# A change to a kernel

A Trainium2 kernel in raw Bass. Each change is traced through the code before it is run; then its result is given, and at the end why.

## The inputs

From the reference program:

~~~python
kernel_name = 'mk_seq_preln_d1_jaxref_r4_4f9719'
~~~

The reference program's inputs, by name, type and shape:

~~~text
L0_attn_x: float32 [8, 512, 256]
L0_attn_Wq: float32 [256, 256]
L0_attn_bq: float32 [256]
L0_attn_Wk: float32 [256, 256]
L0_attn_bk: float32 [256]
L0_attn_Wv: float32 [256, 256]
L0_attn_bv: float32 [256]
L0_attn_Wo: float32 [256, 256]
L0_attn_bo: float32 [256]
L0_ffn_gate_w: float32 [16, 256]
L0_ffn_Wg: float32 [16, 1024, 256]
L0_ffn_Wu: float32 [16, 1024, 256]
L0_ffn_Wd: float32 [16, 256, 1024]
L0_ffn_Sg: float32 [512, 256]
L0_ffn_Su: float32 [512, 256]
L0_ffn_Sd: float32 [256, 512]
~~~

## The kernel

This version passes the check below. Parts that the changes do not touch are left out, as marked.

~~~python
from contextlib import ExitStack
import numpy as np
import concourse.bass as bass
from concourse import mybir
F32 = mybir.dt.float32
F32R = mybir.dt.float32r
BF16 = mybir.dt.bfloat16
I32 = mybir.dt.int32
U32 = mybir.dt.uint32
ALU = mybir.AluOpType
ACT = mybir.ActivationFunctionType
AX = mybir.AxisListType.X
P = 128
B, S, D = 8, 512, 256
T = B * S
NH, DH = 16, 16
WIN = 64
KD = D // P
NT = S // P
E, I, IS = 16, 1024, 512
CAP = T * 2 // E
CT = CAP // P
KI, KS_ = I // P, IS // P
EPS = 1e-5
SCALE = DH ** -0.5
NEG = -1e30
HQ = 4
UB = NH // HQ
# ... lines 29 to 36 stand in the diff
def three(h_l, h_r, l_l, l_r):
    return ((h_l, h_r), (h_l, l_r), (l_l, h_r))
def wait_alone(eng, tally, sem, value):
    eng.wait_ge(sem, value)
    eng.sem_inc(tally[eng.engine], 1)
def build(nc, d):
    with ExitStack() as ctx:
        def sem(name):
            return ctx.enter_context(nc.semaphore(name))
        def scratch(name, shape):
# ... lines 47 to 61 stand in the diff
    with ExitStack() as ctx:
        def sb(name, shape, dt=F32):
            return ctx.enter_context(nc.sbuf_tensor(name, shape, dt))
        group = sb("group", [P, TT, E, CT], BF16)
        wparts = sb("wparts", [P, TT, E, 3], BF16)
        pm = sb("pm", [P, TT, E], BF16)
        with ExitStack() as inner:
            def sbi(name, shape, dt=F32):
                return inner.enter_context(nc.sbuf_tensor(name, shape, dt))
            probs = sbi("probs", [P, NT, B, E])
# ... lines 72 to 83 left out
                    sp.dma_start(before[:], d["before"]).then_inc(c_in, 16)
                    sp.wait_ge(c_in, 32)
            output(nc, d, sem, tally, ident, eps, x1, probs)
# ... lines 87 to 93 stand in the diff
        w32 = sb("wqkv", [P, 3, KD, D])
        w_hi = sb("wqkv_hi", [P, 3, KD, D], F32R)
# ... lines 96 to 105 left out
        qk = sb("qk", [P, 2, 4, KD, S], F32R)
        vx = sb("vx", [P, 2, NT, NH * VW])
# ... lines 108 to 113 left out
        ready = sem("p_ready")
# ... lines 115 to 128 left out
        out_s = [sem("p_out0"), sem("p_out1")]
        with nc.Block() as block:
            @block.sync
            def _(sp):
                sp.dma_start(ident[:], d["ident"]).then_inc(w_in, 16)
                sp.dma_start(bias[:, 0], d["bq"]).then_inc(w_in, 16)
                sp.dma_start(bias[:, 1], d["bk"]).then_inc(w_in, 16)
# ... lines 136 to 140 left out
                def step(i, h, more):
                    b = i * 2 + h
                    if more:
                        sp.wait_ge(xn_s, b + 1)
                        sp.dma_start(x[:, h], d["x"][b + 2]).then_inc(x_in[h], 16)
                    sp.wait_ge(qlo_s, b * 4 + 4)
                    sp.wait_ge(vev_s, b * 2 + 2)
                    sp.dma_start(d["qk"][b].rearrange("c (m p) q -> p c m q", p=P),
                                 qk[:, h].bitcast(F32)).then_inc(out_s[h], 16)
                    sp.dma_start(d["vx"][b].rearrange("(t p) n -> p t n", p=P), vx[:, h]).then_inc(out_s[h], 16)
# ... lines 151 to 155 left out
                for h in range(2):
                    sp.wait_ge(out_s[h], 32 * (B // 2))
            @block.gpsimd
# ... lines 159 to 164 stand in the diff
                act.activation(w_hi[:], w32[:], ACT.Copy).then_inc(whi, 1)
                act.wait_ge(ready, 2)
                def std_of(b):
                    act.wait_ge(mv_s, b * NT + NT)
                    act.activation(std[:], mv[:, :, 1], ACT.Sqrt, bias=eps[:, 0:1]).then_inc(std_s, 1)
                def hi_parts(b, h, first):
                    act.wait_ge(tr_s, b + 1)
                    act.activation(xt_hi[:, h], ps_t[:], ACT.Copy).then_inc(thi_s, 1)
                def qk_hi(b, h, first):
                    for n in range(4):
                        act.wait_ge(qk_s, b * 4 + (n + 1))
                        if n == 0 and not first:
                            act.wait_ge(out_s[h], b * 16 - 16 * h)
                        w, m = n // 2, n % 2
                        act.activation(qk[:, h, 2 * w, m], ps_qk[:, n], ACT.Identity,
                                       bias=bias[:, w, m:m + 1]).then_inc(qhi_s, 1)
                std_of(0)
                hi_parts(0, 0, True)
                def step(b, h, first, more):
                    if more:
                        std_of(b + 1)
                    qk_hi(b, h, first)
                    if more:
                        hi_parts(b + 1, 1 - h, False)
# ... lines 189 to 196 left out
            def _(dve):
                dve.wait_ge(whi, 1)
                dve.tensor_tensor(w_lo[:], w32[:], w_hi[:].bitcast(F32), ALU.subtract).then_inc(wlo, 1)
                def norm(i, h, b, first):
# ... lines 201 to 203 left out
                    for t in range(NT):
                        wait_alone(dve, tally, stat_s, b * NT + (t + 1))
                        dve.bn_aggr(mv[:, t], stats[:, t]).then_inc(mv_s, 1)
                    dve.wait_ge(std_s, b + 1)
                    dve.reciprocal(rstd[:], std[:]).then_inc(rstd_s, 1)
# ... lines 209 to 215 left out
                def lo_parts(b, h):
                    dve.wait_ge(thi_s, b + 1)
                    dve.tensor_tensor(xt_lo[:, h], ps_t[:], xt_hi[:, h].bitcast(F32),
                                      ALU.subtract).then_inc(tlo_s, 1)
                def qkv_parts(b, h, first):
                    for n in range(4):
                        w, m = n // 2, n % 2
                        dve.wait_ge(qhi_s, b * 4 + (n + 1))
                        dve.scalar_tensor_tensor(out=qk[:, h, 2 * w + 1, m], in0=ps_qk[:, n],
                                                 scalar=bias[:, w, m:m + 1], in1=qk[:, h, 2 * w, m].bitcast(F32),
                                                 op0=ALU.add, op1=ALU.subtract).then_inc(qlo_s, 1)
# ... lines 227 to 235 left out
                dve.wait_ge(ready, 2)
# ... lines 237 to 239 left out
                def step(i, b, h, more2, more1):
                    qkv_parts(b, h, False)
                    if more1:
                        lo_parts(b + 1, 1 - h)
                    if more2:
                        norm(i + 1, h, b + 2, False)
# ... lines 246 to 251 left out
            def _(pe):
# ... lines 253 to 289 left out
                def step(b, h, first, more):
                    q_and_k(b, h, first)
                    if more:
                        transposes(b + 1, 1 - h, False)
                    v(b, h, first)
                step(0, 0, True, True)
                step(1, 1, False, True)
                with pe.Fori(1, B // 2 - 1) as i:
                    step(i * 2, 0, False, True)
# ... lines 299 to 305 stand in the diff
        SL = UB
        ident16 = sb("ident16", [P, P], BF16)
# ... lines 308 to 321 stand in the diff
        ps_m = ctx.enter_context(nc.psum_tensor("ps_m", [P, S], F32))
        ps_o = ctx.enter_context(nc.psum_tensor("ps_o", [P, S], F32))
        c_in = sem("a_c_in")
        const = sem("a_const")
        qk_in = [sem(f"a_qk_in{s}") for s in range(SL)]
        v_in = [sem("a_v_in0"), sem("a_v_in1")]
        m_in = [sem(f"a_m_in{s}") for s in range(SL)]
# ... lines 329 to 332 left out
        mthi_s = sem("a_mthi")
        mtlo_s = sem("a_mtlo")
# ... lines 335 to 346 stand in the diff
                    body(b, t, True)
            for t in range(UB):
                body(B - 1, t, t < UB - 2)
        def after(b, t, n):
            return b + (t + n) // UB, (t + n) % UB
# ... lines 352 to 382 stand in the diff
                        dst = qs[M_ROW + c:M_ROW + c + 1, t].rearrange("o h (j q) -> o (h j) q", q=P)
# ... lines 384 to 403 stand in the diff
                def maxima(b, t):
                    for g in range(GJ):
                        j, a = g // 2, g % 2
                        dve.wait_ge(sc_s, b * (UB * GJ) + (t * GJ + g + 1))
                        w = W[j] + (j > 0)
                        if g == 0 and not (isinstance(b, int) and b == 0 and t < 2):
# ... lines 410 to 412 left out
                    dve.wait_ge(mx_s, b * (UB * GJ) + (t + 1) * GJ)
                    if not (isinstance(b, int) and b == 0 and t < 2):
                        dve.wait_ge(mtr_s, b * UB + (t - 1))
                    dve.tensor_scalar(nm[:, t % 2], mx[:, t % 2].rearrange("p h j -> p (h j)"), -1.0, None,
                                      ALU.mult).then_inc(neg_s, 1)
                def m_lo(b, t):
                    dve.wait_ge(mtr_s, b * UB + (t + 1))
                    if not (isinstance(b, int) and b == 0 and t < 2):
                        pb, pt_ = after(b, t, -2)
                        dve.wait_ge(m_in[pt_], pb * 32 + 32)
                    dve.tensor_copy(mt[:, t % 2, 0], ps_m[0:HQ * NT, 0:P]).then_inc(mthi_s, 1)
# ... lines 424 to 439 stand in the diff
                def body(b, t, more):
                    if more or t == UB - 2:
# ... lines 442 to 448 stand in the diff
                    for t in range(UB):
                        body(b, t, True)
                for t in range(UB):
# ... lines 452 to 470 stand in the diff
                    j, a = g // 2, g % 2
                    if g == 0:
                        pe.wait_ge(qk_in[t], b * 96 + 96)
                    if free:
                        pe.wait_ge(mx_s, b * (UB * GJ) + (t * GJ + g - 1))
# ... lines 476 to 482 stand in the diff
                        last = pe.matmul(out, q, ks[0:M_ROW, t, h, LO[j]:HI[j]], start=False, stop=True, skip_group_check=True)
                        if j > 0:
                            last = pe.matmul(ps_s[:, g % 2, c, W[j]:W[j] + 2], q, ks[0:M_ROW, t, h, 0:2],
                                             start=False, stop=True, skip_group_check=True)
                    last.then_inc(sc_s, 1)
                def st_job(b, t, n, free):
                    i, h = n // HQ, n % HQ
# ... lines 490 to 525 stand in the diff
                max_rows(0, 0)
                def body(b, t, more, first=False):
                    for g in range(GJ):
                        if more:
                            score_job(*after(b, t, 2), g, True)
                        for n in (2 * g, 2 * g + 1):
# ... lines 532 to 540 stand in the diff
                    for t in range(UB):
# ... lines 542 to 547 stand in the diff
            return ctx.enter_context(nc.sbuf_tensor(name, shape, dt))
        wo32 = sb("wo32", [P, KD, D])
        wo_hi = sb("wo_hi", [P, KD, D], F32R)
        wo_lo = sb("wo_lo", [P, KD, D], F32R)
        ga32 = sb("ga32", [P, KD, E])
        ga_hi = sb("ga_hi", [P, KD, E], F32R)
# ... lines 554 to 559 stand in the diff
        xb = sb("xb", [P, 2, NT, D])
        hn = sb("hn", [P, 2, NT, D])
        stats = sb("stats3", [P, NT, 6])
        mv = sb("mv3", [P, NT, 2])
# ... lines 564 to 574 stand in the diff
        w_in = sem("o_w_in")
        ot_in = [sem("o_ot_in0"), sem("o_ot_in1")]
# ... lines 577 to 579 left out
        othi_s = sem("o_othi")
        otlo_s = sem("o_otlo")
# ... lines 582 to 588 left out
        hn_s = sem("o_hn")
        tr_s = sem("o_tr")
# ... lines 591 to 616 stand in the diff
                    sp.dma_start(d["hn"].rearrange("(b t p) n -> b p t n", t=NT, p=P)[b], hn[:, h]).then_inc(out_s[h], 16)
                    sp.wait_ge(htlo_s, b + 1)
                    sp.dma_start(d["ht"][b], ht[:, h].bitcast(F32)).then_inc(out_s[h], 16)
                with sp.Fori(0, B // 2 - 1) as i:
# ... lines 621 to 624 left out
                for h in range(2):
                    sp.wait_ge(out_s[h], 32 * (B // 2))
            @block.gpsimd
            def _(pool):
                def step(i, h, first):
                    b = i * 2 + h
# ... lines 631 to 637 stand in the diff
                    pool.tensor_tensor(xb[:, h], x[:, h], bo[:].unsqueeze(1).to_broadcast([P, NT, D]), ALU.add).then_inc(xb_s, 1)
                pool.wait_ge(w_in, 48)
                step(0, 0, True)
                step(0, 1, True)
                with pool.Fori(1, B // 2) as i:
# ... lines 643 to 645 left out
            def _(act):
                act.wait_ge(w_in, 48)
# ... lines 648 to 657 stand in the diff
                def rest(b, h, first):
                    act.wait_ge(tr_s, b + 1)
# ... lines 660 to 667 stand in the diff
                def step(i, b, h, first, more2, more1):
                    if more2:
                        ot_parts(i + 1, b + 2, h, False)
                    if more1:
                        std_of(b + 1)
                    rest(b, h, first)
                step(0, 0, 0, True, True, True)
                step(0, 1, 1, True, True, True)
                with act.Fori(1, B // 2 - 1) as i:
                    step(i, i * 2, 0, False, True, True)
# ... lines 678 to 688 stand in the diff
                        dve.wait_ge(wo_s, b * 2 + (n + 1))
                        dve.tensor_tensor(x1[:, bass.ds(b * NT + 2 * n, 2), :], ps_w[:, n], xb[:, h, 2 * n:2 * n + 2],
                                          ALU.add).then_inc(x1_s, 1)
                    for t in range(NT):
                        if t % 2 == 0:
                            wait_alone(dve, tally, x1_s, b * 2 + (t // 2 + 1))
                        dve.bn_stats(stats[:, t], x1[:, b * NT + t, :]).then_inc(stat_s, 1)
                    for t in range(NT):
                        wait_alone(dve, tally, stat_s, b * NT + (t + 1))
                        dve.bn_aggr(mv[:, t], stats[:, t]).then_inc(mv_s, 1)
                    dve.wait_ge(std_s, b + 1)
                    dve.reciprocal(rstd[:], std[:]).then_inc(rstd_s, 1)
                    dve.wait_ge(rstd_s, b + 1)
                    if not first:
                        dve.wait_ge(out_s[h], b * 16 - 16 * h)
                        dve.wait_ge(tr_s, b - 1)
                    for t in range(NT):
                        last = dve.tensor_scalar(hn[:, h, t], x1[:, b * NT + t, :], mv[:, t, 0:1], rstd[:, t:t + 1],
                                                 ALU.subtract, ALU.mult)
                    last.then_inc(hn_s, 1)
# ... lines 709 to 736 stand in the diff
                    pe.wait_ge(otlo_s, b + 1)
                    for n in range(2):
                        if not first:
                            pe.wait_ge(x1_s, b * 2 + (n - 1))
                        for j in range(2):
                            ts = slice((2 * n + j) * P, (2 * n + j + 1) * P)
# ... lines 743 to 748 left out
                def transposes(b, h, first):
# ... lines 750 to 752 left out
                    for k in range(KD):
                        for t in range(NT):
                            last = pe.transpose(ps_t[:, k, t * P:(t + 1) * P], hn[:, h, t, k * P:(k + 1) * P], ident[:])
                    last.then_inc(tr_s, 1)
# ... lines 757 to 763 stand in the diff
                        for k in range(KD):
                            for l, r in three(ht[:, h, 0, k, ts], ga_hi[:, k], ht[:, h, 1, k, ts], ga_lo[:, k]):
                                last = pe.matmul(ps_g[:, t], l, r, start=m == 0, stop=m == 3 * KD - 1)
                                m += 1
                    last.then_inc(gate_s, 1)
                pe.wait_ge(wlo, 2)
                wo(0, 0, True)
                def step(b, h, first, more):
# ... lines 772 to 778 stand in the diff
                    step(i * 2, 0, False, True)
# ... lines 780 to 785 stand in the diff
            return ctx.enter_context(nc.sbuf_tensor(name, shape, dt))
        w_in32 = sb("sw32", [P, 2 * KD * IS + KS_ * D])
# ... lines 788 to 796 left out
        ge = sb("ge4", [P, 2, S])
# ... lines 798 to 829 left out
        out_s = [sem("s_out0"), sem("s_out1")]
        with nc.Block() as block:
            @block.sync
            def _(sp):
# ... lines 834 to 837 left out
                def step(b, h, more):
                    if more:
                        sp.wait_ge(gu_s, b * KS_ + KS_)
                        sp.dma_start(ht[:, h].bitcast(F32), d["ht"][b + 2]).then_inc(ht_in[h], 16)
                    sp.wait_ge(yev_s, b * NT + NT)
                    sp.dma_start(d["out"].rearrange("(b t p) n -> b p t n", t=NT, p=P)[b], ob[:, h]).then_inc(out_s[h], 16)
# ... lines 844 to 848 left out
                for h in range(2):
                    sp.wait_ge(out_s[h], 16 * (B // 2))
            @block.gpsimd
            def _(pool):
                with pool.Fori(0, B // 2) as i:
                    for h in range(2):
                        for m in range(KS_):
                            pool.wait_ge(hhi_s, i * (2 * KS_) + (h * KS_ + m + 1))
                            pool.tensor_tensor(h_lo[:, h, m], h32[:, m % 2], h_hi[:, h, m].bitcast(F32),
                                               ALU.subtract).then_inc(hlo_s, 1)
# ... lines 859 to 862 left out
                def step(b, h, first):
                    for m in range(KS_):
                        act.wait_ge(gu_s, b * KS_ + (m + 1))
                        if not (first and m < 2):
                            act.wait_ge(h_s, b * KS_ + (m - 1))
                        act.activation(ge[:, m % 2], ps_gu[:, m % 2, 0], ACT.Gelu).then_inc(gelu_s, 1)
                        act.wait_ge(h_s, b * KS_ + (m + 1))
                        if m == 0 and not first:
                            act.wait_ge(y_s, b * NT)
                        act.activation(h_hi[:, h, m], h32[:, m % 2], ACT.Copy).then_inc(hhi_s, 1)
# ... lines 873 to 961 left out
def rank(nc, d, sem, ident, probs, pe_, cur, blk, before, slot1, pm, jt, group, wparts):
    with ExitStack() as ctx:
        def sb(name, shape, dt=F32):
            return ctx.enter_context(nc.sbuf_tensor(name, shape, dt))
# ... lines 966 to 975 left out
        ge = sb("ge5", [P, CT, T // P * E])
# ... lines 977 to 983 left out
        with nc.Block() as block:
# ... lines 985 to 989 left out
            def _(dve):
                def done(ins):
# ... lines 992 to 1020 left out
                flat = slot1[:].rearrange("p t e -> p (t e)")
# ... lines 1022 to 1044 left out
def experts(nc, d, sem, tally, ident, pm, group, wparts):
# ... lines 1046 to 1048 left out
    with ExitStack() as ctx:
        def sb(name, shape, dt=F32):
            return ctx.enter_context(nc.sbuf_tensor(name, shape, dt))
# ... lines 1052 to 1073 left out
        ge = sb("ge6", [P, 2, CAP])
# ... lines 1075 to 1082 left out
        const = sem("e_const")
# ... lines 1084 to 1105 left out
        def loop(eng, body, peel_first=True):
            body(0, 0, True, True)
            body(1, 1, False, True)
            with eng.Fori(1, E // 2 - 1) as i:
                body(i * 2, 0, False, True)
                body(i * 2 + 1, 1, False, True)
            body(E - 2, 0, False, True)
            body(E - 1, 1, False, False)
        def steps_of(w):
            return -(-(w + 1) * KD * I // STEP)
        with nc.Block() as block:
            @block.sync
            def _(sp):
                sp.dma_start(iota32[:], d["iota"]).then_inc(c_in, 16)
                sp.dma_start(ids32[:], d["ids"]).then_inc(c_in, 16)
                def load(e, n):
                    sp.dma_start(w32[:, n * KD * I:(n + 1) * KD * I], d["We"][e, :, n * KD * I:(n + 1) * KD * I]).then_inc(w_in[n], 16)
# ... lines 1123 to 1132 left out
            def _(pool):
# ... lines 1134 to 1141 left out
                def body(e, s, first, more):
                    for m in range(KI):
                        pool.wait_ge(hhi_s, e * KI + (m + 1))
                        pool.tensor_tensor(h_lo[:, m], h32[:, m % 2], h_hi[:, m].bitcast(F32), ALU.subtract).then_inc(hlo_s, 1)
                        if m == 4 and more:
                            gather(e + 1, 1 - s)
                    for c in range(CT):
                        wait_alone(pool, tally, ys_s, e * CT + (c + 1))
                        if c == 0 and not first:
                            wait_alone(pool, tally, sc_s, e * (16 * CT))
                        pool.indirect_dma_start(d["out"], bass.IndirectOffsetOnAxis(ap=idx[:, s, c:c + 1], axis=0),
                                                ys[:, s, c], None, compute_op=ALU.add).then_inc(sc_s, 16)
# ... lines 1154 to 1156 left out
            def _(act):
# ... lines 1158 to 1170 left out
                def body(e, s, first, more):
# ... lines 1172 to 1195 left out
            def _(dve):
# ... lines 1197 to 1241 left out
                def body(e, s, first, more):
# ... lines 1243 to 1262 left out
            def _(pe):
# ... lines 1264 to 1282 left out
                def body(e, s, first, more):
# ... lines 1284 to 1314 left out
def _mask():
# ... lines 1316 to 1318 left out
    first = np.where(near | (p == 0) | (c == 0), 0.0, NEG)
    c = np.arange(2 * P)[None]
    rest = np.where((c >= p) & (c <= p + 2 * WIN), 0.0, NEG)
    return np.concatenate([first, rest], 1).astype(np.float32)
def _layouts(a):
    def rows(w):
# ... lines 1325 to 1341 left out
    same = p[:, None] % E == p[None] % E
# ... lines 1343 to 1365 left out
~~~

## The check

Each version is built for the chip and then run in the instruction-level simulator with its race detector on. The run must end, and the outputs must be finite and agree with the reference within bounds. A version can fail by a data race, a semaphore race, a deadlock, NaN or inf, wrong values, a read of memory that it has not written, or a refusal by the build. The simulator fills memory that was never written with NaN and refuses most reads of bytes that still belong to an earlier tile.

## Change 1, to the kernel above

~~~diff
--- before.py
+++ after.py
@@ -29,8 +29,7 @@
 NU = B * UB
 VW = 32
 ROWS = 50
-M_ROW = 32
-C_ROW = 34
+M_ROW = 48
 LO = [0] + [P * i - WIN for i in range(1, NT)]
 HI = [S] + [min(P * i + P + WIN, S) for i in range(1, NT)]
 W = [h - l for l, h in zip(LO, HI)]
@@ -47,15 +46,19 @@
             return nc.dram_tensor(name, shape, F32).ap()
         d["qk"] = scratch("qk_parts", (B, 4, D, S))
         d["vx"] = scratch("v_ext", (B, S, NH * VW))
-        d["ot"] = scratch("attn_t", (B, D, S))
+        d["ot"] = scratch("attn_t", (B, UB, P, S))
+        d["rden"] = scratch("rden", (B, NH, S))
         d["hn"] = scratch("h_rows", (T, D))
         d["ht"] = scratch("h_t", (B, P, 2, KD, S))
         ident = ctx.enter_context(nc.sbuf_tensor("ident", [P, P], F32))
         bias = ctx.enter_context(nc.sbuf_tensor("bias_qk", [P, 2, KD], F32))
         eps = ctx.enter_context(nc.sbuf_tensor("eps", [P, 1], F32))
         tally = {nc.vector.engine: sem("tally_dve"), nc.gpsimd.engine: sem("tally_pool")}
-        project(nc, d, sem, tally, ident, bias, eps)
-        attend(nc, d, sem, tally, ident)
+        att = ctx.enter_context(ExitStack())
+        ks = att.enter_context(nc.sbuf_tensor("ks", [ROWS, UB, HQ, S], F32R))
+        project(nc, d, sem, tally, ident, bias, eps, ks)
+        attend(nc, d, sem, tally, ident, ks)
+        att.close()
         mlp(nc, d, sem, tally, ident, eps)
 def mlp(nc, d, sem, tally, ident, eps):
     TT = T // P
@@ -87,7 +90,7 @@
             shared(nc, d, sem, ident, x1, probs, seg, cur, blk)
             rank(nc, d, sem, ident, probs, seg, cur, blk, before, slot1, pm, jt, group, wparts)
         experts(nc, d, sem, tally, ident, pm, group, wparts)
-def project(nc, d, sem, tally, ident, bias, eps):
+def project(nc, d, sem, tally, ident, bias, eps, ks):
     with ExitStack() as ctx:
         def sb(name, shape, dt=F32):
             return ctx.enter_context(nc.sbuf_tensor(name, shape, dt))
@@ -159,6 +162,7 @@
             def _(pool):
                 pool.memset(vx[:], 1.0).then_inc(ready, 1)
                 pool.memset(eps[:], EPS).then_inc(ready, 1)
+                pool.memset(ks[32:ROWS].bitcast(F32), 1.0)
             @block.scalar
             def _(act):
                 act.wait_ge(w_in, 16 * 7)
@@ -299,7 +303,7 @@
                     step(i * 2 + 1, 1, False, True)
                 step(B - 2, 0, False, True)
                 step(B - 1, 1, False, False)
-def attend(nc, d, sem, tally, ident):
+def attend(nc, d, sem, tally, ident, ks):
     with ExitStack() as ctx:
         def sb(name, shape, dt=F32):
             return ctx.enter_context(nc.sbuf_tensor(name, shape, dt))
@@ -308,14 +312,11 @@
         m32 = sb("mask32", [P, S + 2 * P])
         mask = sb("mask16", [P, S + 2 * P], BF16)
         qs = sb("qs", [ROWS, SL, HQ, S], F32R)
-        ks = sb("ks", [ROWS, SL, HQ, S], F32R)
         vx = sb("vxu", [P, 2, NT, HQ * VW])
         mx = sb("mx", [P, 2, HQ, NT])
         nm = sb("nm", [P, 2, HQ * NT])
         mt = sb("mt", [HQ * NT, 2, 2, P], F32R)
-        pt = [sb(f"pt{i}", [P, HQ, W[i] + (i > 0)]) for i in range(NT)]
-        den = sb("den", [P, S])
-        rec = sb("rec", [P, S])
+        pt = [sb(f"pt{i}", [P, 2, HQ, W[i] + (i > 0)]) for i in range(NT)]
         on = sb("on", [P, 2, S])
         ps_s = ctx.enter_context(nc.psum_tensor("ps_s", [P, 2, 2, S], F32))
         ps_p = ctx.enter_context(nc.psum_tensor("ps_p", [P, 2, S], F32))
@@ -335,12 +336,14 @@
         st_s = sem("a_st")
         exp_s = sem("a_exp")
         av_s = sem("a_av")
-        den_s = sem("a_den")
-        rec_s = sem("a_rec")
+        sel_s = sem("a_sel")
         nrm_s = sem("a_nrm")
         out_s = [sem("a_out0"), sem("a_out1")]
         GJ = HQ // 2 * NT
         SJ = HQ * NT
+        EJ = SJ + HQ
+        EOF = [0] + [HQ * (i + 2) for i in range(NT)]
+        N0 = P + WIN
         def loop(eng, body):
             with eng.Fori(0, B - 1) as b:
                 for t in range(UB):
@@ -352,31 +355,31 @@
         with nc.Block() as block:
             @block.gpsimd
             def _(pool):
-                def load(b, t):
-                    for part, row, dst in ((0, 0, qs), (0, 16, qs), (1, C_ROW, qs), (2, 0, ks), (3, 16, ks), (2, C_ROW, ks)):
-                        src = d["qk"][b, part, t * HQ * DH:(t + 1) * HQ * DH, :].rearrange("(h c) q -> c h q", c=DH)
-                        pool.dma_start(dst[row:row + DH, t].bitcast(F32), src).then_inc(qk_in[t], 16)
                 def load_v(b, t):
                     pool.dma_start(vx[:, t % 2], d["vx"][b].rearrange("(t p) n -> p t n", p=P)[:, :, t * HQ * VW:(t + 1) * HQ * VW]).then_inc(v_in[t % 2], 16)
-                pool.wait_ge(const, 3)
-                for t in range(UB):
-                    load(0, t)
+                def window(b, t, i):
+                    wait_alone(pool, tally, exp_s, b * (UB * EJ) + (t * EJ + EOF[i + 1]))
+                    for lo, hi, sign in ((0, P, 1), (P, W[i], -1)):
+                        part = pt[i][:, t % 2, :, lo:hi]
+                        last = pool.affine_select(out=part, in_=part, pattern=[[0, HQ], [sign, hi - lo]],
+                                                  compare_op=ALU.is_ge, fill=0.0, base=0, channel_multiplier=-sign)
+                    last.then_inc(sel_s, 1)
                 for t in range(2):
                     load_v(0, t)
-                def body(b, t):
-                    pool.wait_ge(st_s, b * (UB * SJ) + (t + 1) * SJ)
-                    load(b + 1, t)
-                    pool.wait_ge(av_s, b * (UB * NT) + (t + 1) * NT)
-                    load_v(*after(b, t, 2))
-                with pool.Fori(0, B - 1) as b:
-                    for t in range(UB):
-                        body(b, t)
-                for t in range(UB - 2):
-                    pool.wait_ge(av_s, (B - 1) * (UB * NT) + (t + 1) * NT)
-                    load_v(B - 1, t + 2)
+                def body(b, t, more):
+                    for i in range(1, NT):
+                        window(b, t, i)
+                    if more:
+                        pool.wait_ge(av_s, b * UB + (t + 1))
+                        load_v(*after(b, t, 2))
+                loop(pool, body)
             @block.sync
             def _(sp):
                 sp.dma_start(m32[:], d["mask"]).then_inc(c_in, 16)
+                def load(b, t):
+                    for part, row, dst in ((0, 0, qs), (0, 16, qs), (1, 32, qs), (2, 0, ks), (3, 16, ks), (2, 32, ks)):
+                        src = d["qk"][b, part, t * HQ * DH:(t + 1) * HQ * DH, :].rearrange("(h c) q -> c h q", c=DH)
+                        sp.dma_start(dst[row:row + DH, t].bitcast(F32), src).then_inc(qk_in[t], 16)
                 def m_rows(b, t):
                     sp.wait_ge(mtlo_s, b * UB + (t + 1))
                     for c in range(2):
@@ -384,20 +387,30 @@
                         sp.dma_start(dst.bitcast(F32), mt[:, t % 2, c].bitcast(F32)).then_inc(m_in[t], 16)
                 def store(b, t):
                     sp.wait_ge(nrm_s, b * UB + (t + 1))
-                    for h in range(HQ):
-                        r = (t * HQ + h) * DH
-                        sp.dma_start(d["ot"][b, r:r + DH, :], on[32 * h:32 * h + DH, t % 2]).then_inc(out_s[t % 2], 16)
+                    sp.dma_start(d["ot"][b, t], on[:, t % 2]).then_inc(out_s[t % 2], 16)
+                for t in range(UB):
+                    load(0, t)
                 m_rows(0, 0)
-                def body(b, t, more):
-                    if more or t == UB - 2:
+                def body(b, t, load_next, first=False):
+                    if load_next or t < UB - 1:
                         m_rows(*after(b, t, 1))
-                    store(b, t)
-                loop(sp, body)
+                    if load_next:
+                        sp.wait_ge(st_s, b * (UB * SJ) + (t + 1) * SJ)
+                        load(b + 1, t)
+                    if not first:
+                        store(*after(b, t, -1))
+                for t in range(UB):
+                    body(0, t, True, t == 0)
+                with sp.Fori(1, B - 1) as b:
+                    for t in range(UB):
+                        body(b, t, True)
+                for t in range(UB):
+                    body(B - 1, t, False)
+                store(B - 1, UB - 1)
                 for h in range(2):
-                    sp.wait_ge(out_s[h], 16 * HQ * NU // 2)
+                    sp.wait_ge(out_s[h], 16 * NU // 2)
             @block.vector
             def _(dve):
-                dve.memset(ks[M_ROW:ROWS].bitcast(F32), 1.0).then_inc(const, 1)
                 dve.wait_ge(c_in, 16)
                 dve.tensor_copy(mask[:], m32[:]).then_inc(const, 1)
                 dve.tensor_copy(ident16[:], ident[:]).then_inc(const, 1)
@@ -424,16 +437,6 @@
                     dve.wait_ge(mthi_s, b * UB + (t + 1))
                     dve.tensor_tensor(mt[:, t % 2, 1], ps_m[0:HQ * NT, 0:P], mt[:, t % 2, 0].bitcast(F32),
                                       ALU.subtract).then_inc(mtlo_s, 1)
-                def normalise(b, t):
-                    n = b * UB + (t + 1)
-                    wait_alone(dve, tally, av_s, b * (UB * NT) + (t + 1) * NT)
-                    dve.stream_shuffle(den[:], ps_o[:], list(range(DH, 32)) * 2).then_inc(den_s, 1)
-                    dve.wait_ge(den_s, n)
-                    dve.reciprocal(rec[:], den[:]).then_inc(rec_s, 1)
-                    dve.wait_ge(rec_s, n)
-                    if not (isinstance(b, int) and b == 0 and t < 2):
-                        dve.wait_ge(out_s[t % 2], b * (16 * HQ * UB // 2) + 16 * HQ * (t // 2))
-                    dve.tensor_tensor(on[:, t % 2], ps_o[:], rec[:], ALU.mult).then_inc(nrm_s, 1)
                 maxima(0, 0)
                 maxima(0, 1)
                 m_lo(0, 0)
@@ -442,7 +445,6 @@
                         m_lo(*after(b, t, 1))
                     if more:
                         maxima(*after(b, t, 2))
-                    normalise(b, t)
                 for t in range(UB):
                     body(0, t, True)
                 with dve.Fori(1, B - 1) as b:
@@ -452,19 +454,30 @@
                     body(B - 1, t, t < UB - 2)
             @block.scalar
             def _(act):
+                def out_rows(b, t):
+                    act.wait_ge(av_s, b * UB + (t + 1))
+                    if not (isinstance(b, int) and b == 0 and t < 2):
+                        act.wait_ge(out_s[t % 2], b * (16 * UB // 2) + 16 * (t // 2))
+                    act.activation(on[:, t % 2], ps_o[:], ACT.Copy).then_inc(nrm_s, 1)
                 def body(b, t, first):
                     for n in range(SJ):
                         i, h = n // HQ, n % HQ
                         act.wait_ge(st_s, b * (UB * SJ) + (t * SJ + n + 1))
-                        if h == 0 and not first:
-                            act.wait_ge(av_s, b * (UB * NT) + ((t - 1) * NT + i + 1))
-                        w = W[i] + (i > 0)
-                        act.activation(pt[i][:, h, :], ps_p[:, n % 2, 0:w], ACT.Exp, scale=SCALE).then_inc(exp_s, 1)
+                        if n == 0 and not (isinstance(b, int) and b == 0 and t < 2):
+                            act.wait_ge(av_s, b * UB + (t - 1))
+                        w = W[i] + 1 if i else N0
+                        act.activation(pt[i][:, t % 2, h, 0:w], ps_p[:, n % 2, 0:w], ACT.Exp, scale=SCALE).then_inc(exp_s, 1)
+                        if i == 0:
+                            act.activation(pt[0][0:1, t % 2, h, N0:S], ps_p[0:1, n % 2, N0:S], ACT.Exp,
+                                           scale=SCALE).then_inc(exp_s, 1)
+                        if n == SJ // 2 and not first:
+                            out_rows(*after(b, t, -1))
                 for t in range(UB):
                     body(0, t, t == 0)
                 with act.Fori(1, B) as b:
                     for t in range(UB):
                         body(b, t, False)
+                out_rows(B - 1, UB - 1)
             @block.tensor
             def _(pe):
                 def score_job(b, t, g, free):
@@ -476,7 +489,6 @@
                     for c in range(2):
                         h = 2 * a + c
                         q = qs[0:M_ROW, t, h, j * P:(j + 1) * P]
-                        q2 = qs[C_ROW:C_ROW + DH, t, h, j * P:(j + 1) * P]
                         m_off = 0 if j == 0 else S
                         out = ps_s[:, g % 2, c, 0:W[j]]
                         pe.matmul(out, ident16[:], mask[:, m_off:m_off + W[j]], start=True, stop=False, skip_group_check=True)
@@ -490,36 +502,49 @@
                     if n == 0:
                         pe.wait_ge(m_in[t], b * 32 + 32)
                     if free:
-                        pe.wait_ge(exp_s, b * (UB * SJ) + (t * SJ + n - 1))
-                    m_off = 0 if i == 0 else S
-                    out = ps_p[:, n % 2, 0:W[i]]
+                        done = [EOF[j] + (k + 1) * (2 if j == 0 else 1) for j in range(NT) for k in range(HQ)]
+                        pe.wait_ge(exp_s, b * (UB * EJ) + (t * EJ + (done[n - 2] if n > 1 else done[n - 2] - EJ)))
                     k = ks[:, t, h, i * P:(i + 1) * P]
-                    pe.matmul(out, ident16[:], mask[:, m_off:m_off + W[i]], start=True, stop=False, skip_group_check=True)
-                    last = pe.matmul(out, k, qs[:, t, h, LO[i]:HI[i]], start=False, stop=True, skip_group_check=True)
-                    if i > 0:
+                    if i == 0:
+                        out = ps_p[:, n % 2, 0:N0]
+                        pe.matmul(out, ident16[:], mask[:, 0:N0], start=True, stop=False, skip_group_check=True)
+                        pe.matmul(out, k, qs[:, t, h, 0:N0], start=False, stop=True, skip_group_check=True)
+                        last = pe.matmul(ps_p[:, n % 2, N0:S], k, qs[:, t, h, N0:S], start=False, stop=True,
+                                         skip_group_check=True)
+                    else:
+                        pe.matmul(ps_p[:, n % 2, 0:W[i]], k, qs[:, t, h, LO[i]:HI[i]], start=True, stop=True,
+                                  skip_group_check=True)
                         last = pe.matmul(ps_p[:, n % 2, W[i]:W[i] + 2], k, qs[:, t, h, 0:2], start=False, stop=True,
                                          skip_group_check=True)
                     last.then_inc(st_s, 1)
-                def times_v(b, t, i, first):
-                    pe.wait_ge(exp_s, b * (UB * SJ) + (t * SJ + (i + 1) * HQ))
-                    if i == 0:
-                        pe.wait_ge(v_in[t % 2], b * (16 * UB // 2) + 16 * (t // 2 + 1))
-                        if not first:
-                            pe.wait_ge(nrm_s, b * UB + t)
-                    for h in range(HQ):
-                        last = pe.matmul(ps_o[32 * h:32 * h + 32, LO[i]:HI[i]], vx[:, t % 2, i, h * VW:(h + 1) * VW],
-                                         pt[i][:, h, 0:W[i]], start=i == 0, stop=i == NT - 1, skip_group_check=True)
-                    if i > 0:
-                        for h in range(HQ):
-                            last = pe.matmul(ps_o[32 * h:32 * h + 32, 0:1], vx[:, t % 2, i, h * VW:(h + 1) * VW],
-                                             pt[i][:, h, W[i]:W[i] + 1], start=False, stop=i == NT - 1, skip_group_check=True)
+                def times_v(b, t, first):
+                    pe.wait_ge(sel_s, b * (UB * (NT - 1)) + (t + 1) * (NT - 1))
+                    pe.wait_ge(v_in[t % 2], b * (16 * UB // 2) + 16 * (t // 2 + 1))
+                    if not first:
+                        pe.wait_ge(nrm_s, b * UB + t)
+                    for i in range(NT):
+                        for part in ("window", "rest"):
+                            for h in range(HQ):
+                                rows = slice(32 * h, 32 * h + 32)
+                                v = vx[:, t % 2, i, h * VW:(h + 1) * VW]
+                                p_ = pt[i][:, t % 2, h]
+                                if part == "window":
+                                    n = N0 if i == 0 else W[i]
+                                    last = pe.matmul(ps_o[rows, LO[i]:LO[i] + n], v, p_[:, 0:n], start=i == 0, stop=True,
+                                                     skip_group_check=True)
+                                elif i == 0:
+                                    last = pe.matmul(ps_o[rows, N0:S], v[0:1], p_[0:1, N0:S], start=False, stop=True,
+                                                     skip_group_check=True)
+                                else:
+                                    last = pe.matmul(ps_o[rows, 0:1], v, p_[:, W[i]:W[i] + 1], start=False, stop=True,
+                                                     skip_group_check=True)
                     last.then_inc(av_s, 1)
                 def max_rows(b, t):
                     pe.wait_ge(neg_s, b * UB + (t + 1))
                     if not (isinstance(b, int) and b * UB + t == 0):
                         pe.wait_ge(mtlo_s, b * UB + t)
                     pe.transpose(ps_m[0:HQ * NT, 0:P], nm[:, t % 2], ident[:]).then_inc(mtr_s, 1)
-                pe.wait_ge(const, 3)
+                pe.wait_ge(const, 2)
                 for t in range(2):
                     for g in range(GJ):
                         score_job(0, t, g, t > 0 or g > 1)
@@ -532,9 +557,9 @@
                             st_job(b, t, n, not first or n > 1)
                         if g == 1 and (more or t == UB - 2):
                             max_rows(*after(b, t, 1))
-                        if g % 2 and g > 1:
-                            times_v(b, t, g // 2 - 1, first)
-                    times_v(b, t, NT - 1, first)
+                        if g == GJ // 2 and not first:
+                            pb, pt_ = after(b, t, -1)
+                            times_v(pb, pt_, isinstance(b, int) and b == 0 and t == 1)
                 for t in range(UB):
                     body(0, t, True, t == 0)
                 with pe.Fori(1, B - 1) as b:
@@ -542,6 +567,7 @@
                         body(b, t, True)
                 for t in range(UB):
                     body(B - 1, t, t < UB - 2)
+                times_v(B - 1, UB - 1, False)
 def output(nc, d, sem, tally, ident, eps, x1, probs):
     with ExitStack() as ctx:
         def sb(name, shape, dt=F32):
@@ -554,6 +580,14 @@
         ga_lo = sb("ga_lo", [P, KD, E], F32R)
         bo = sb("bo", [P, D])
         ot = sb("ot", [P, 2, KD, S])
+        on = sb("on3", [P, 2, KD, S])
+        rd = sb("rd", [P, 2, KD, S])
+        den = sb("den", [P, S])
+        logits = sb("logits", [P, NT, B, E])
+        gl = sb("gl", [P, NT, B, E])
+        gmax = sb("gmax", [P, NT * B])
+        gs = sb("gs", [P, NT * B])
+        gr = sb("gr", [P, NT * B])
         ot_hi = sb("ot_hi", [P, 2, KD, S], F32R)
         ot_lo = sb("ot_lo", [P, 2, KD, S], F32R)
         x = sb("x3", [P, 2, NT, D])
@@ -564,11 +598,6 @@
         std = sb("std3", [P, NT])
         rstd = sb("rstd3", [P, NT])
         ht = sb("ht", [P, 2, 2, KD, S], F32R)
-        gmax = sb("gmax", [P, NT])
-        gl = sb("gl", [P, NT, E])
-        ge = sb("ge", [P, NT, E])
-        gs = sb("gs", [P, NT])
-        gr = sb("gr", [P, NT])
         ps_w = ctx.enter_context(nc.psum_tensor("ps_w", [P, 2, 2, D], F32))
         ps_t = ctx.enter_context(nc.psum_tensor("ps_t3", [P, KD, S], F32))
         ps_g = ctx.enter_context(nc.psum_tensor("ps_g", [P, NT, E], F32))
@@ -591,26 +620,38 @@
         hthi_s = sem("o_hthi")
         htlo_s = sem("o_htlo")
         gate_s = sem("o_gate")
-        gmax_s = sem("o_gmax")
-        gl_s = sem("o_gl")
+        lg_s = sem("o_lg")
+        soft_s = sem("o_soft")
         ge_s = sem("o_ge")
-        gs_s = sem("o_gs")
-        gr_s = sem("o_gr")
-        pr_s = sem("o_pr")
+        den_in = sem("o_den_in")
+        rden_s = sem("o_rden")
+        rden_out = sem("o_rden_out")
+        on_s = sem("o_on")
         out_s = [sem("o_out0"), sem("o_out1")]
         with nc.Block() as block:
             @block.sync
             def _(sp):
                 def load(b, h):
-                    sp.dma_start(ot[:, h], d["ot"][b].rearrange("(k p) q -> p k q", p=P)).then_inc(ot_in[h], 16)
+                    for k in range(KD):
+                        for u in range(UB // KD):
+                            src = d["ot"][b, k * (UB // KD) + u].rearrange("(h r) q -> h r q", r=32)[:, 0:DH]
+                            sp.dma_start(ot[u * HQ * DH:(u + 1) * HQ * DH, h, k], src).then_inc(ot_in[h], 16)
+                        sp.dma_start(rd[:, h, k], d["rden"][b, k * (NH // KD):(k + 1) * (NH // KD), :].unsqueeze(1)
+                                     .to_broadcast([NH // KD, DH, S])).then_inc(ot_in[h], 16)
                     sp.dma_start(x[:, h], d["x"][b]).then_inc(x_in[h], 16)
+                for b in range(B):
+                    src = d["ot"][b].rearrange("t (h r) q -> t h r q", r=32)[:, :, DH, :]
+                    sp.dma_start(den[b * NH:(b + 1) * NH], src).then_inc(den_in, 16)
                 for dst, src in ((wo32, "Wo"), (ga32, "gate"), (bo, "bo")):
                     sp.dma_start(dst[:], d[src]).then_inc(w_in, 16)
+                sp.wait_ge(rden_s, 1)
+                sp.dma_start(d["rden"].rearrange("b h q -> (b h) q"), den[:]).then_inc(rden_out, 16)
+                sp.wait_ge(rden_out, 16)
                 load(0, 0)
                 load(1, 1)
                 def step(b, h, more):
                     if more:
-                        sp.wait_ge(otlo_s, b + 1)
+                        sp.wait_ge(on_s, b + 1)
                         sp.wait_ge(xb_s, b + 1)
                         load(b + 2, h)
                     sp.wait_ge(hn_s, b + 1)
@@ -631,7 +672,7 @@
                     pool.wait_ge(othi_s, b + 1)
                     if not first:
                         pool.wait_ge(wo_s, b * 2 - 2)
-                    pool.tensor_tensor(ot_lo[:, h], ot[:, h], ot_hi[:, h].bitcast(F32), ALU.subtract).then_inc(otlo_s, 1)
+                    pool.tensor_tensor(ot_lo[:, h], on[:, h], ot_hi[:, h].bitcast(F32), ALU.subtract).then_inc(otlo_s, 1)
                     pool.wait_ge(x_in[h], i * 16 + 16)
                     if not first:
                         pool.wait_ge(x1_s, b * 2 - 2)
@@ -648,10 +689,10 @@
                 act.activation(wo_hi[:], wo32[:], ACT.Copy).then_inc(whi, 1)
                 act.activation(ga_hi[:], ga32[:], ACT.Copy).then_inc(whi, 1)
                 def ot_parts(i, b, h, first):
-                    act.wait_ge(ot_in[h], i * 16 + 16)
+                    act.wait_ge(on_s, b + 1)
                     if not first:
                         act.wait_ge(wo_s, b * 2 - 2)
-                    act.activation(ot_hi[:, h], ot[:, h], ACT.Copy).then_inc(othi_s, 1)
+                    act.activation(ot_hi[:, h], on[:, h], ACT.Copy).then_inc(othi_s, 1)
                 def std_of(b):
                     act.wait_ge(mv_s, b * NT + NT)
                     act.activation(std[:], mv[:, :, 1], ACT.Sqrt, bias=eps[:, 0:1]).then_inc(std_s, 1)
@@ -660,8 +701,6 @@
                     if not first:
                         act.wait_ge(out_s[h], b * 16 - 16 * h)
                     act.activation(ht[:, h, 0], ps_t[:], ACT.Copy).then_inc(hthi_s, 1)
-                    act.wait_ge(gl_s, b + 1)
-                    act.activation(ge[:], gl[:], ACT.Exp).then_inc(ge_s, 1)
                 ot_parts(0, 0, 0, True)
                 ot_parts(0, 1, 1, True)
                 std_of(0)
@@ -678,11 +717,18 @@
                     step(i, i * 2 + 1, 1, False, True, True)
                 step(0, B - 2, 0, False, False, True)
                 step(0, B - 1, 1, False, False, False)
+                act.wait_ge(soft_s, 2)
+                act.activation(gl[:], gl[:], ACT.Exp).then_inc(ge_s, 1)
             @block.vector
             def _(dve):
                 dve.wait_ge(whi, 2)
                 dve.tensor_tensor(wo_lo[:], wo32[:], wo_hi[:].bitcast(F32), ALU.subtract).then_inc(wlo, 1)
                 dve.tensor_tensor(ga_lo[:], ga32[:], ga_hi[:].bitcast(F32), ALU.subtract).then_inc(wlo, 1)
+                def divide(i, b, h, first):
+                    dve.wait_ge(ot_in[h], i * 96 + 96)
+                    if not first:
+                        dve.wait_ge(otlo_s, b - 1)
+                    dve.tensor_tensor(on[:, h], ot[:, h], rd[:, h], ALU.mult).then_inc(on_s, 1)
                 def residual_norm(b, h, first):
                     dve.wait_ge(xb_s, b + 1)
                     for n in range(2):
@@ -709,28 +755,45 @@
                 def rest(b, h):
                     dve.wait_ge(hthi_s, b + 1)
                     dve.tensor_tensor(ht[:, h, 1], ps_t[:], ht[:, h, 0].bitcast(F32), ALU.subtract).then_inc(htlo_s, 1)
+                def keep_logits(b):
                     dve.wait_ge(gate_s, b + 1)
-                    dve.tensor_reduce(gmax[:], ps_g[:], AX, ALU.max).then_inc(gmax_s, 1)
-                    dve.wait_ge(gmax_s, b + 1)
-                    dve.tensor_tensor(gl[:], ps_g[:], gmax[:].unsqueeze(2).to_broadcast([P, NT, E]),
-                                      ALU.subtract).then_inc(gl_s, 1)
-                    dve.wait_ge(ge_s, b + 1)
-                    dve.tensor_reduce(gs[:], ge[:], AX, ALU.add).then_inc(gs_s, 1)
-                    dve.wait_ge(gs_s, b + 1)
-                    dve.reciprocal(gr[:], gs[:]).then_inc(gr_s, 1)
-                    dve.wait_ge(gr_s, b + 1)
-                    dve.tensor_tensor(probs[:, :, b, :], ge[:],
-                                      gr[:].unsqueeze(2).to_broadcast([P, NT, E]), ALU.mult).then_inc(pr_s, 1)
+                    dve.tensor_copy(logits[:, :, b, :], ps_g[:]).then_inc(lg_s, 1)
+                dve.wait_ge(den_in, 16 * B)
+                dve.reciprocal(den[:], den[:]).then_inc(rden_s, 1)
+                divide(0, 0, 0, True)
+                divide(0, 1, 1, True)
                 residual_norm(0, 0, True)
-                residual_norm(1, 1, True)
-                rest(0, 0)
-                with dve.Fori(1, B // 2) as i:
-                    residual_norm(i * 2, 0, False)
-                    rest(i * 2 - 1, 1)
-                    residual_norm(i * 2 + 1, 1, False)
-                    rest(i * 2, 0)
-                rest(B - 1, 1)
-                dve.wait_ge(pr_s, B)
+                def step(i, b, h, more2, more1, first=False):
+                    if more2:
+                        divide(i + 1, b + 2, h, False)
+                    if more1:
+                        residual_norm(b + 1, 1 - h, first)
+                    rest(b, h)
+                    if not first:
+                        keep_logits(b - 1)
+                step(0, 0, 0, True, True, True)
+                step(0, 1, 1, True, True)
+                with dve.Fori(1, B // 2 - 1) as i:
+                    step(i, i * 2, 0, True, True)
+                    step(i, i * 2 + 1, 1, True, True)
+                step(0, B - 2, 0, False, True)
+                step(0, B - 1, 1, False, False)
+                keep_logits(B - 1)
+                flat = "p q j e -> p (q j) e"
+                wide = [P, NT * B, E]
+                dve.wait_ge(lg_s, B)
+                dve.tensor_reduce(gmax[:], logits[:].rearrange(flat), AX, ALU.max).then_inc(soft_s, 1)
+                dve.wait_ge(soft_s, 1)
+                dve.tensor_tensor(gl[:].rearrange(flat), logits[:].rearrange(flat), gmax[:].unsqueeze(2).to_broadcast(wide),
+                                  ALU.subtract).then_inc(soft_s, 1)
+                dve.wait_ge(ge_s, 1)
+                dve.tensor_reduce(gs[:], gl[:].rearrange(flat), AX, ALU.add).then_inc(soft_s, 1)
+                dve.wait_ge(soft_s, 3)
+                dve.reciprocal(gr[:], gs[:]).then_inc(soft_s, 1)
+                dve.wait_ge(soft_s, 4)
+                dve.tensor_tensor(probs[:].rearrange(flat), gl[:].rearrange(flat), gr[:].unsqueeze(2).to_broadcast(wide),
+                                  ALU.mult).then_inc(soft_s, 1)
+                dve.wait_ge(soft_s, 5)
             @block.tensor
             def _(pe):
                 def wo(b, h, first):
@@ -757,7 +820,7 @@
                 def gate(b, h, first):
                     pe.wait_ge(htlo_s, b + 1)
                     if not first:
-                        pe.wait_ge(gl_s, b)
+                        pe.wait_ge(lg_s, b)
                     for t in range(NT):
                         ts = slice(t * P, (t + 1) * P)
                         m = 0
@@ -772,7 +835,8 @@
                     if more:
                         wo(b + 1, 1 - h, False)
                     transposes(b, h, first)
-                    gate(b, h, first)
+                    if not first:
+                        gate(b - 1, 1 - h, isinstance(b, int) and b == 1)
                 step(0, 0, True, True)
                 step(1, 1, False, True)
                 with pe.Fori(1, B // 2 - 1) as i:
@@ -780,6 +844,7 @@
                     step(i * 2 + 1, 1, False, True)
                 step(B - 2, 0, False, True)
                 step(B - 1, 1, False, False)
+                gate(B - 1, 1, False)
 def shared(nc, d, sem, ident, x1, probs, pe_, cur, blk):
     with ExitStack() as ctx:
         def sb(name, shape, dt=F32):
~~~

### Trace

1. Hunks in order.
- `M_ROW` 32 becomes 48; `C_ROW` goes; `ROWS` stays 50.
- `d["ot"]` becomes (B, UB, P, S); new DRAM `rden`; `ks` is allocated before `project`.
- `project`: pool memsets `ks[32:ROWS]` to 1.0 with no increment.
- `attend`: `pt` is double-buffered on `t % 2`; `den`, `rec`, `den_s`, `rec_s` go; new `sel_s`, `EJ` = 20, `EOF` = [0, 8, 12, 16, 20], `N0` = 192.
- Pool: q/k loads go; `affine_select` on `pt[1..3]`.
- Sync: q/k loads arrive, third part at row 32; one store per unit.
- DVE: `ks` memset and `normalise` go.
- ACT: `out_rows` copies `ps_o`; two exps per head for i = 0.
- PE: new `st_job`; `times_v` once per unit; `const` wait 2.
- `output`: new `on`, `rd`, `den`, `logits`; divide on DVE; softmax moved to the end; `gate` delayed one batch.

2. Rows of `qs` and `ks`. Loads fill rows 0-15, 16-31, 32-47 of both: q hi, hi, lo against k hi, lo, hi. `m_rows` writes `qs` rows 48, 49. `ks` rows 48-49 come from the memset; rows 32-47 are overwritten by the load. `score_job` reads `0:M_ROW` = 48 rows, `st_job` 50. All are written. Is the unsignalled memset ordered before the sync loads and PE reads? It sits in the block of `project`; `attend` already reads `ident`, loaded in that block, with no wait of its own and reallocates that block's SBUF, so the block end separates the two. The memset starts at partition 32 and covers 18 partitions, writing an F32 view as the removed DVE memset did.

3. `const` now has two increments and PE waits 2. `qk_in[t]`: six DMAs, 96, matching `b * 96 + 96`. Reload of slot t follows `st_s >= b*64 + (t+1)*16`, the last `st_job` of that unit; its score jobs came earlier on PE, and the Trainium skill, "TensorE: Matmul & The Clock Gate", states that matmuls end in program order.

4. `exp_s`. Per unit: i = 0 gives 8, the rest 4 each, 20 = `EJ`. `done` = [2,4,6,8,9..12,13..16,17..20]. `st_job` n = 2 waits 2, both exps of n = 0, same `ps_p` slot. n = 0 waits `done[-2] - 20` = -1 relative, exp n = 14 of the previous unit; n = 1 waits 0 relative, exp n = 15. `window` i = 1 waits `EOF[2]` = 12, i = 3 waits 20. These agree.

5. PSUM bits. i = 0: the mask matmul with `start=True` clears the bank's bits on all 128 partitions; `N0:S` with `start=False` then overwrites. i > 0: W = 256, 256, 192; columns `W[i]:W[i]+2` lie outside the started write and overwrite. `ps_o`: each head owns a quadrant; the i = 0 window starts it over 0:192; "rest" writes 192:512 with K = 1 onto clear bits; later windows add. This follows the Trainium skill, "PSUM — Partial Sum Buffer".

6. Masking. For i > 0, column c is query 128i - 64 + c, partition p is key 128i + p; valid when p <= c <= p + 128. First select keeps c - p >= 0 on 0:128; second keeps p - c' >= 0 with c' = c - 128. For i = 0, queries from 192 see only key 0, which is the `[0:1]` exp and matmul; `pt[0]` rows 1-127 past 192 are never read. Can the now unmasked exp overflow? Its argument is 0.25 × (score - row max), on layer-normed inputs with DH = 16; reaching 88 is implausible, and the select replaces those entries with 0.0.

7. `pt` slot reuse. With u = 4b + t, ACT at n = 0 waits `av_s >= u - 1`, `times_v` of unit u - 2. That comes after `sel_s` of u - 2, so pool's writes are covered. `times_v(u)` waits `sel_s >= 3(u+1)`, which follows `exp_s` 20, covering `pt[0]`. The increment sits only on the second select; the two selects touch disjoint columns on the same partitions, each core handling its own 16 in order.

8. Cycle check for body u. PE at g = 4 has issued `st_job` up to n = 9, then `times_v(u-1)` waits `nrm_s >= u - 1`, `out_rows(u-2)`, done in ACT body u - 1. ACT after n = 8 runs `out_rows(u-1)`, needing `av_s >= u`, which that call gives; PE's n = 9 needed only exp n = 7. Unit 0 gets `first` true at b = 0, t = 1. `out_rows(2)` waits `out_s[0] >= 16`, store 0, issued in sync body 1 after `nrm_s >= 1`; b = 1, t = 0 waits 32, two even stores. Sync body u: `m_rows(u+1)`, wait `st_s`, load, `store(u-1)`; PE's scores for (b+1, t) come in body u + 2. Pool's `av_s >= u + 1` comes in PE body u + 1, before `window(u+1)` is needed in body u + 2; `load_v(u+2)` is needed in body u + 3. Final `out_s`: 16 × 32 / 2 = 256, sixteen stores each. No cycle appears.

9. `output` loads. Per batch: 2 × (2 + 1) = 6 DMAs on `ot_in`, 96, matching `i * 96 + 96`. Partition u×64 + h×16 + c of chunk k is head 8k + 4u + h; `rd` partition head×16 + c matches. `den` partition b×16 + 4t + h takes row 16 of each 32-row group, the first row that the old shuffle `range(DH, 32)` used. In-place reciprocal waits `den_in` 128; `rden` store waits `rden_s`, loads wait `rden_out`. The destinations are 2-D and the sources 3-D with equal element counts; how the builder pairs such shapes, the Trainium skill does not say.

10. `on`, `ot`, `rd` reuse. `load(b+2)` waits `on_s >= b + 1`. `divide(b+2)` waits `otlo_s >= b + 1`, which follows `othi_s`, so both readers of `on[:, h]` are done. `divide(2)` comes before `residual_norm(1)`; sync's `load(2)` needs only `on_s`, `xb_s` 1. `residual_norm(1)` keeps `first` true; b = 2 waits `out_s[0] >= 32`, stores needing `htlo_s` 1 from `rest(0)`, already issued.

11. Delayed `gate`. PE step b: `wo(b+1)`, `transposes(b)`, `gate(b-1)`. ACT `rest(b)` overwrites `ht[:, h, 0]`, read by `gate(b-2)`. It waits `tr_s >= b + 1`; `transposes(b)` follows `gate(b-2)`, issued in step b - 1, so the read has ended. DVE's `ht[:, h, 1]` write follows `hthi_s`. `gate(b-1)` waits `lg_s >= b - 1`, `keep_logits(b-2)` from DVE step b - 1, whose own wait is for `gate(b-2)`. `gate(0)` has `first` true. The waits inside `transposes` are left out. The softmax tail chains `lg_s` 8, `soft_s` 1, 2, `ge_s`, 3, 4, 5.

12. Space. `attend`: `qs`, `ks` 32 KiB each, `pt` 8 × (512 + 257 + 257 + 193) × 4 ≈ 38 KiB; far from 208 KiB. `project` gains 32 KiB on `qk` 32, `vx` 16 and weights near 18, with lines left out. `output` gains about 23 KiB; its total cannot be formed.

13. No printed line gives an unmet count, an unwritten read or a cycle. The riskiest new accesses are the unsignalled `ks` memset, closed by the end of the `project` block, and the `ht` overwrite under the delayed `gate`, closed by `act.wait_ge(tr_s, b + 1)`. Residual risk lies in the detector's view of the first `affine_select`, in space, and in the DMA shapes. The forecast is a pass.

Verdict before the run: it passes the check (chance of passing: 62 in 100).

### Result

The version failed with a data race.

~~~text
RaceCondition: Serialization hazard (Pool instruction with Q7 core 2 writing SBUF partitions 32-47 then Pool instruction with Q7 core 0 writing SBUF partitions 32-47): the earlier instruction is Pool instruction #6 and engine Pool is only synchronized with Pool instructions through #4 when the current instruction issues; two Q7 cores both reading, or both writing, the same 16 SBUF partitions at the same time can corrupt data and hang the Pool engine (seen on trn2 hardware). Make the Pool engine wait for the earlier instruction's completion before it issues the current one.
Earlier instruction:
I-141 :  PL Memset out=[dt.float32@eps_set:[[1, 128], [1, 1]]] mode=Const constant=925353388  update:S[p_ready]++1
Current instruction:
I-142 :  PL Memset out=[dt.float32@ks_set+262144:[[8192, 18], [1, 8192]]] mode=Const constant=1065353216 
~~~

## Trying a fix

The message says that I-141, Pool instruction #6, writes partitions 32-47 with Q7 core 2, and that I-142 writes them with core 0 while Pool is synchronized only through #4. I-141 is `pool.memset(eps[:], EPS)`, on 128 partitions from 0, so partition 32 belongs to core 32 / 16 = 2. I-142 is the added `pool.memset(ks[32:ROWS].bitcast(F32), 1.0)`, on 18 partitions. Cores are counted from the operand's start, so core 0 takes 32-47. Different bytes do not help, and no wait separates the two. The repair must make Pool wait for the two counted memsets: `ready` at 2. The `ks` memset also ends without a signal, so the next block rests on the block end alone; a third increment and a wait for 3 supply its completion. Both printed `affine_select` calls start at partition 0.

~~~diff
--- before.py
+++ after.py
@@ -163,5 +163,7 @@
                 pool.memset(vx[:], 1.0).then_inc(ready, 1)
                 pool.memset(eps[:], EPS).then_inc(ready, 1)
-                pool.memset(ks[32:ROWS].bitcast(F32), 1.0)
+                pool.wait_ge(ready, 2)
+                pool.memset(ks[32:ROWS].bitcast(F32), 1.0).then_inc(ready, 1)
+                pool.wait_ge(ready, 3)
             @block.scalar
             def _(act):
~~~

`ready` reaches 2 only when the `vx` and `eps` memsets are complete, so core 0 cannot meet core 2 on partitions 32-47. The third increment is ordered after the first two, so the waits of ACT and DVE for 2 stay sound, and Pool waits on nothing that needs another engine. No space is added. The run stopped early, so a fault in the new attention or `output` stages may still be hidden; that is the main risk. Chance of passing: 76 in 100.

The patched version passed the check.

The run confirms that the reported hazard is gone; the patched version was not run on a chip. The wait for 2 cures the reported fault. The third increment and the wait for 3 play no part in that. "The repair must make Pool wait" is too strong: by the core count, a `ks` memset from partition 0 would also keep each group with one core. The change is kept whole, and no other printed place needs mending.

## Why change 1 failed

The rule that decides comes from the message: two Q7 cores must not both write, or both read, the same 16 partitions at once, whichever bytes they touch. The Trainium skill, "GPSIMD Engine Reference", says that consecutive Pool instructions are no barrier between cores. Before the change both printed memsets on Pool started at partition 0, so each group kept one core, and the `ks` memset ran on DVE.

The trace in hindsight. Step 2 examined the right instruction but asked only whether it was "ordered before the sync loads and PE reads". It noted "The memset starts at partition 32 and covers 18 partitions" and closed with "as the removed DVE memset did". The F32 view is indeed the same, but the memset had moved from DVE to Pool, and the preceding Pool instruction was not looked at.

The start at partition 32 after two memsets from partition 0, together with the skill's warning on consecutive Pool instructions, gave grounds for suspicion.

Step 13 named this memset among the riskiest but closed it "by the end of the `project` block", which concerns what comes later and not the memset before it. Step 7's "each core handling its own 16 in order" holds because both selects start at partition 0. Step 12's "about 23 KiB" recounts to about 22. The patched version passed, so no second fault showed.

To carry over. When a Pool instruction is added or moved onto Pool and starts at a different partition from the Pool instructions before it, check whether different cores then take the same 16 partitions. If they do, look for a wait on the earlier instruction's completion, even where the tensors share no bytes. Ordering against later readers does not settle this.
